# A change to a kernel

A Trainium2 kernel in raw Bass. Each change is traced through the code before it is run; then its result is given, and at the end why.

## The inputs

From the reference program:

~~~python
kernel_name = 'mk_seq_preln_d1_jaxref_r8_657a26'
~~~

The reference program's inputs, by name, type and shape:

~~~text
L0_attn_x: float32 [1, 2048, 128]
L0_attn_wq: float32 [128, 128]
L0_attn_bq: float32 [128]
L0_attn_wk: float32 [128, 128]
L0_attn_bk: float32 [128]
L0_attn_wv: float32 [128, 128]
L0_attn_bv: float32 [128]
L0_attn_wo: float32 [128, 128]
L0_attn_bo: float32 [128]
L0_attn_wqi: float32 [64, 128]
L0_attn_bqi: float32 [64]
L0_attn_wki: float32 [64, 128]
L0_attn_bki: float32 [64]
L0_ffn_ln1_w: float32 [128]
L0_ffn_ln1_b: float32 [128]
L0_ffn_w_qkv: float32 [128, 384]
L0_ffn_w_proj: float32 [128, 128]
L0_ffn_ln2_w: float32 [128]
L0_ffn_ln2_b: float32 [128]
L0_ffn_gate_w: float32 [128, 8]
L0_ffn_gate_b: float32 [8]
L0_ffn_w1: float32 [8, 128, 512]
L0_ffn_w2: float32 [8, 512, 128]
~~~

## The kernel

This version passes the check below. Parts that the changes do not touch are left out, as marked.

~~~python
from contextlib import ExitStack
import concourse.bass as bass
from concourse import mybir
F32 = mybir.dt.float32
BF16 = mybir.dt.bfloat16
I32 = mybir.dt.int32
ALU = mybir.AluOpType
ACT = mybir.ActivationFunctionType
AX_X = mybir.AxisListType.X
P = 128
S = 2048
D = 128
H = 16
DH = D // H
WORK = 64
ASSOC = S - WORK
TOPK = 64
IDX = 64
E = 8
HID = 4 * D
EPS = 1e-5
SCALE = float(DH) ** -0.5
QG = 512
GROUPS = S // QG
TPG = QG // P
TILES = S // P
PASSES = 2
PAIRS = H // 2
PPP = PAIRS // PASSES
STEPS = TILES * PPP
GSTEPS = PASSES * STEPS
SLOTS = 6
KQ = SLOTS * DH
KROWS = KQ + 3
VW = DH + 1
Q_PART = (0, 0, 0, 1, 1, 2)
K_PART = (0, 1, 2, 0, 1, 0)
MASK = 2.0 ** 117
TAKEN = -3.0e38
KEPT = 3.0e38
STRIPES = 64
TIE = 2.0 ** -100
SHIFT = (0.0, 48.0)
LIMIT = (72.0, 116.0)
ROUNDS = TOPK // 8
COPIES = -(-ASSOC // QG)
PIECES = COPIES + STRIPES // 8 + ROUNDS + 1
FIRST_PIECE = 22
def piece_at(s):
    k = s - FIRST_PIECE
    return divmod(k, PIECES) if 0 <= k < TPG * PIECES else None
def count_at(s):
    k = s - 6 - FIRST_PIECE
    return k // PIECES if 0 <= k < TPG * PIECES and k % PIECES == PIECES - 1 else None
CHECK_STEP = 114
CAREFUL_STEP = 121
def masked_on_vector(g, s):
    return s % 2 == 0 and (s % 8 != 6 or g == GROUPS - 1)
MASKED_BEFORE = [[sum(masked_on_vector(g, i) for i in range(s)) for s in range(GSTEPS + 1)] for g in range(GROUPS)]
def vector_masks(g, s):
    return sum(MASKED_BEFORE[i][GSTEPS] for i in range(g)) + MASKED_BEFORE[g][s]
def build(nc, in_, out):
    ctx = ExitStack()
    with ctx:
        def sb(name, shape, dt):
            return ctx.enter_context(nc.sbuf_tensor(name, shape, dt))
        def ps(name, shape, dt):
            return ctx.enter_context(nc.psum_tensor(name, shape, dt))
        def sem(name):
            return ctx.enter_context(nc.semaphore(name))
        x = sb("x", [P, TILES, D], F32)
        xT = sb("xT", [P, S], F32)
        Qs = sb("Qs", [P, 2, S], BF16)
        Ks = sb("Ks", [P, 2, S], BF16)
        KA = sb("KA", [P, PAIRS, S], BF16)
        QA = sb("QA", [P, H, QG], BF16)
        VA = sb("VA", [P, TILES, H, VW], F32)
        Pb = sb("Pb", [P, 4, 2 * QG], F32)
        MT = sb("MT", [P, 2, TILES, QG], BF16)
        Mq = sb("Mq", [P, 2, S], BF16)
        sw = sb("sw", [P, ASSOC], F32)
        tie = sb("tie", [P, S], F32)
        kiT = sb("kiT", [IDX, S], F32)
        qiT = sb("qiT", [IDX, S], F32)
        OT = sb("OT", [P, PASSES, 2, QG], F32)
        msc = sw[0:H, 0:2 * QG].rearrange("p (a n) -> p a n", a=2)
        att = sb("att", [P, TPG, D], F32)
        attT = sb("attT", [P, QG], F32)
        Ms = sb("Ms", [H, 3, QG], BF16)
        mx = sb("mx", [P, TILES, H], F32)
        ngm = sb("ngm", [P, TILES, H], F32)
        nq = sb("nq", [P, TILES, H], F32)
        ok = sb("ok", [P, TILES, H], F32)
        mv = sb("mv", [P, TILES, 2], F32)
        st = sb("st", [P, TILES, 6], F32)
        ve = sb("ve", [P, TILES], F32)
        rs = sb("rs", [P, TILES], F32)
        rt = sb("rt", [P, TILES], F32)
        mhalf = sb("mhalf", [P, TILES], F32)
        top8 = sb("top8", [P, 8], F32)
        cand = sb("cand", [P, STRIPES * 8], F32)
        cnt = sb("cnt", [P, TILES], F32)
        cm = sb("cm", [P, 4], F32)
        rec = sb("rec", [P, 2, H], F32)
        kn = sb("kn", [H, GROUPS], F32)
        kd = sb("kd", [H, 2 + H], F32)
        fl = sb("fl", [P, 4], F32)
        fli = sb("fli", [1, GROUPS + 1], I32)
        ident = sb("ident", [P, P], F32)
        identb = sb("identb", [P, P], BF16)
        ones = sb("ones", [H, P], F32)
        hmask = sb("hmask", [P, H], F32)
        w_q = sb("w_q", [P, 2, D], F32)
        w_k = sb("w_k", [P, 2, D], F32)
        w_v = sb("w_v", [P, 2, D], F32)
        w_o = sb("w_o", [P, 2, D], F32)
        w_i = sb("w_i", [P, 2, IDX], F32)
        colb = sb("colb", [P, 8], F32)
        bv = sb("bv", [P, D], F32)
        bo = sb("bo", [P, D], F32)
        gw = sb("gw", [P, E], F32)
        gb = sb("gb", [P, E], F32)
        rank = sb("rank", [P, E], F32)
        Lo = Mq
        y = tie[:, :].rearrange("p (t d) -> p t d", d=D)
        mtflat = MT[:, :, :, :].rearrange("p a b c -> p (a b c)")
        Kbd = mtflat[:, 0:2 * H * WORK].rearrange("p (a h n) -> p a h n", a=2, h=H)
        sqq = Pb[:, 0, 0:QG]
        sqk = Pb[:, 0, QG:2 * QG]
        qf = Pb[:, 1, 0:QG]
        qr = Pb[:, 1, QG:2 * QG]
        kf = Pb[:, 2, 0:QG]
        kr = Pb[:, 2, QG:2 * QG]
        w1 = mtflat[:, 0:2 * E * HID].bitcast(F32).rearrange("p (e h) -> p e h", e=E)
        w2 = mtflat[:, 2 * E * HID:4 * E * HID].bitcast(F32).rearrange("p (e c d) -> p e c d", e=E, c=4)
        hT = Pb[:, :, :].rearrange("p a b -> p (a b)").rearrange("p (a c n) -> p a c n", a=2, c=4)
        lg = sb("lg", [P, TPG, E], F32)
        l1 = sb("l1", [P, TPG, E], F32)
        lm = sb("lm", [P, TPG], F32)
        oh = sb("oh", [P, TPG, E], F32)
        acc = attT[:, :].rearrange("p (t d) -> p t d", d=D)
        qm = attT[:, :].bitcast(BF16)[:, 0:2 * P].rearrange("p (a n) -> p a n", a=2)
        cs = att[:, :, :].rearrange("p t d -> p (t d)")
        Sp = ps("Sp", [P, 4, QG], F32)
        Po = ps("Po", [P, 2, QG], F32)
        X = ps("X", [P, 2, QG], F32)
        qd = [nc.dram_tensor(f"q_rows{a}", [D, SLOTS, S], BF16).ap() for a in range(2)]
        kd_ = [nc.dram_tensor(f"k_rows{a}", [D, SLOTS, S], BF16).ap() for a in range(2)]
        md = [nc.dram_tensor(f"shift_rows{a}", [3, H, S], BF16).ap() for a in range(2)]
        s_x = [sem(f"x_loaded{g}") for g in range(GROUPS)]
        s_w = sem("weights_loaded")
        s_moe_w = sem("expert_weights_loaded")
        s_const = sem("constants_ready")
        s_id0 = sem("identity_zeroed")
        s_id = sem("identity_ready")
        s_init = sem("vector_init_done")
        s_ones = sem("operands_filled")
        s_var = sem("variance_ready")
        s_pow = sem("rsqrt_guess_ready")
        s_xg = sem("normalised_tiles_ready")
        s_xt_ps = sem("tiles_transposed")
        s_xT = sem("xT_ready")
        s_q_ps = sem("q_projected")
        s_k_ps = sem("k_projected")
        s_v_ps = sem("v_projected")
        s_i_ps = sem("index_projected")
        s_qf = sem("q_float_ready")
        s_kf = sem("k_float_ready")
        s_qs = sem("q_parts_ready")
        s_ks = sem("k_parts_ready")
        s_va = sem("values_ready")
        s_iT = sem("index_rows_ready")
        s_sqq = sem("q_squares_ready")
        s_sqk = sem("k_squares_ready")
        s_nq_ps = sem("q_norms_summed")
        s_kn_ps = sem("k_norms_summed")
        s_kn = sem("k_norm_max_taken")
        s_kbd = sem("window_keys_ready")
        s_win_ps = sem("window_scores_ready")
        s_win = sem("window_max_taken")
        s_ngm = sem("shift_ready")
        s_m_ps = sem("shift_transposed")
        s_ms = sem("shift_parts_ready")
        s_kdg = sem("k_norm_diagonal_ready")
        s_kb_ps = sem("k_norm_spread")
        s_ok = sem("bound_checked")
        s_ok_ps = sem("bound_transposed")
        s_flag = sem("flag_ready")
        s_qd = sem("q_rows_stored")
        s_kd = sem("k_rows_stored")
        s_md = sem("shift_rows_stored")
        s_ka = sem("k_operand_loaded")
        s_qa = [sem(f"q_operand_loaded{i}") for i in range(PASSES)]
        s_qk = sem("scores_ready")
        s_exp = sem("weights_exp_done")
        s_pv = sem("weights_used")
        s_po = sem("outputs_copied")
        s_ot_ps = sem("outputs_transposed")
        s_att = sem("outputs_normalised")
        s_attT_ps = sem("att_transposed")
        s_attT = sem("attT_ready")
        s_wo_ps = sem("att_projected")
        s_res = sem("residual_added")
        s_idx_ps = sem("index_scores_ready")
        s_idx = sem("index_scores_copied")
        s_mq = sem("mask_ready")
        s_mt = [sem(f"mask_transposed{i}") for i in range(2)]
        s_ln2 = sem("moe_tiles_ready")
        s_g_ps = sem("gate_scores_ready")
        s_h_ps = sem("hidden_ready")
        s_h = sem("gelu_done")
        s_y_ps = sem("expert_output_ready")
        s_y = sem("expert_output_added")
        s_fin = sem("result_ready")
        s_out = sem("result_stored")
        s_chain = sem("vector_chain")
        s_vm = sem("weights_masked")
        s_cnt = sem("selection_counted")
        s_cok = sem("counts_checked")
        s_cok_ps = sem("counts_transposed")
        s_cflag = sem("count_flag_ready")
        class Careful:
            def __init__(self, n):
                self.idx_ps = sem(f"c{n}_index_scores_ready")
                self.idx = sem(f"c{n}_index_scores_copied")
                self.mq = sem(f"c{n}_mask_ready")
                self.mt = sem(f"c{n}_mask_transposed")
                self.q = sem(f"c{n}_head_q_ready")
                self.sc = sem(f"c{n}_scores_ready")
                self.add = sem(f"c{n}_scores_masked")
                self.red = sem(f"c{n}_chunk_max_taken")
                self.mx = sem(f"c{n}_head_max_taken")
                self.ngm = sem(f"c{n}_shift_ready")
                self.m_ps = sem(f"c{n}_shift_transposed")
                self.ms = sem(f"c{n}_shift_parts_ready")
                self.md = sem(f"c{n}_shift_rows_stored")
                self.chain = sem(f"c{n}_vector_chain")
        care = [Careful(n) for n in range(GROUPS + 1)]
        block = ctx.enter_context(nc.Block())
        @block.sync
        def _(sp):
            for g in range(GROUPS):
                sp.dma_start(x[:, g * TPG:(g + 1) * TPG, :],
                             in_["x"].rearrange("b (t p) d -> p (b t) d", p=P)[:, g * TPG:(g + 1) * TPG, :]
# ... lines 245 to 258 left out
            def store_parts(a):
                for part, slots, dram, done in ((Ks, K_PART, kd_[a], s_kd), (Qs, Q_PART, qd[a], s_qd)):
                    sp.wait_ge(s_ks if part is Ks else s_qs, GROUPS * (a + 1))
                    for slot in range(SLOTS):
                        src = part[:, slots[slot], :] if slots[slot] < 2 else Lo[:, int(part is Ks), :]
                        sp.dma_start(dram[:, slot, :], src).then_inc(done, 16)
            def load_k(a):
                sp.wait_ge(s_kd, 16 * SLOTS * (a + 1))
                if a:
                    sp.wait_ge(s_qk, GROUPS * GSTEPS)
                else:
                    sp.wait_ge(s_ones, 4)
                rows = kd_[a].rearrange("(j hx d) s n -> hx (d s) j n", hx=2, d=DH)
                for hx in range(2):
                    sp.dma_start(KA[64 * hx:64 * hx + KQ, :, :], rows[hx]).then_inc(s_ka, 16)
            def store_shifts(a):
                for g in range(GROUPS):
                    sp.wait_ge(s_ms, GROUPS * a + g + 1)
                    sp.dma_start(md[a].rearrange("s h n -> h s n")[:, :, g * QG:(g + 1) * QG], Ms[:, :, :]
                                 ).then_inc(s_md, 16)
            def load_q(G, hh):
                a, g = divmod(G, GROUPS)
                if g == 0 and hh == 0:
                    sp.wait_ge(s_qd, 16 * SLOTS * (a + 1))
                    sp.wait_ge(s_md, 16 * GROUPS * (a + 1))
                if 2 * G + hh >= 2:
                    sp.wait_ge(s_qk, STEPS * (2 * G + hh - 1))
# ... lines 286 to 294 left out
            def transpose_mask(t):
                sp.wait_ge(s_cnt, t + 1)
                g, tt = divmod(t, TPG)
                if g >= 2 and tt == 0:
                    sp.wait_ge(s_qk, GSTEPS * (g - 1))
                    sp.wait_ge(s_vm, vector_masks(g - 2, GSTEPS))
                sp.dma_start_transpose(MT[:, g % 2, :, tt * P:(tt + 1) * P], Mq[:, t % 2, :]
                                       ).then_inc(s_mt[t % 2], 16)
            def careful(a, groups, c):
                if a == 0:
                    g = groups[0]
                    for i in range(2):
                        sp.wait_ge(s_mt[i], 16 * 2 * (g + 1))
                    for tt in range(TPG):
                        sp.wait_ge(c.mq, tt + 1)
                        sp.dma_start_transpose(MT[:, g % 2, :, tt * P:(tt + 1) * P], Mq[:, tt % 2, :]
                                               ).then_inc(c.mt, 16)
                        sp.wait_ge(c.mt, 16 * (tt + 1))
                for i, g in enumerate(groups):
                    sp.wait_ge(c.ms, i + 1)
                    sp.dma_start(md[a].rearrange("s h n -> h s n")[:, :, g * QG:(g + 1) * QG], Ms[:, :, :]
                                 ).then_inc(c.md, 16)
                    sp.wait_ge(c.md, 16 * (i + 1))
# ... lines 318 to 321 left out
            for g in range(GROUPS):
# ... lines 323 to 326 left out
                with sp.If(fine == 0):
                    if g == 0:
                        sp.wait_ge(s_md, 16 * GROUPS)
                    careful(0, [g], care[g])
                load_q(g, 0)
# ... lines 332 to 337 left out
            with sp.If(fine == 0):
                sp.wait_ge(s_md, 16 * 2 * GROUPS)
                careful(1, list(range(GROUPS)), care[GROUPS])
            load_q(GROUPS, 0)
# ... lines 342 to 385 left out
        def _(act):
            def prologue(a):
                for g in range(GROUPS):
                    G = GROUPS * a + g
# ... lines 390 to 408 left out
            def count(t):
                act.wait_ge(s_mq, t + 1)
                m = Mq[:, t % 2, 0:ASSOC]
                nc.scalar.activation(m, m, ACT.Identity, accum_out=cnt[:, t:t + 1]).then_inc(s_cnt, 1)
            def attention(a):
                for G in range(GROUPS * a, GROUPS * (a + 1)):
                    for s in range(GSTEPS):
                        if a == 0 and G + 1 < GROUPS and count_at(s) is not None:
                            count((G + 1) * TPG + count_at(s))
                        n = GSTEPS * G + s
                        act.wait_ge(s_qk, n + 1)
                        if n >= 4:
                            act.wait_ge(s_pv, (n - 4) // 2 + 1)
                        nc.scalar.activation(Pb[:, n % 4, :], Sp[:, 2 * (n % 2):2 * (n % 2) + 2, :], ACT.Exp
                                             ).then_inc(s_exp, 1)
# ... lines 424 to 430 left out
            for g in range(GROUPS):
                G = 2 * GROUPS + g
# ... lines 433 to 444 left out
        def _(pe):
            mm = nc.tensor.matmul
            def transpose_tiles(G):
                pe.wait_ge(s_xg, G + 1)
                if G:
                    pe.wait_ge(s_xT, G)
                for tt in range(TPG):
                    last = nc.tensor.transpose(X[:, 0, tt * P:(tt + 1) * P], att[:, tt, :], ident[:, :])
                last.then_inc(s_xt_ps, 1)
                pe.wait_ge(s_xT, G + 1)
            def prologue(a):
                if a:
                    pe.wait_ge(s_res, GROUPS)
                for g in range(GROUPS):
                    G = GROUPS * a + g
# ... lines 460 to 508 left out
                for g in range(GROUPS):
                    G = GROUPS * a + g
# ... lines 511 to 520 left out
            def index_chunk(t, c):
                i = 4 * t + c
                w = min(QG, ASSOC - c * QG)
                if i >= 2:
                    pe.wait_ge(s_idx, i - 1)
                mm(X[:, c % 2, 0:w], qiT[:, t * P:(t + 1) * P], kiT[:, c * QG:c * QG + w], start=True, stop=True
                   ).then_inc(s_idx_ps, 1)
            def check_counts(g):
                pe.wait_ge(s_cok, g + 1)
                nc.tensor.transpose(X[0:1, 1, 0:P], fl[:, 2:3], ident[:, :]).then_inc(s_cok_ps, 1)
            def exact_max(i, t, c):
                with pe.Fori(0, H) as h:
                    pe.wait_ge(c.q, h + (i * H + 1))
                    for ch in range(4):
                        if ch >= 2:
                            pe.wait_ge(c.red, h * 4 + (4 * i * H + ch - 1))
                        for n, (qp, kp) in enumerate(((0, 0), (0, 1), (1, 0))):
                            last = mm(X[:, ch % 2, :], qm[:, qp, :], Ks[:, kp, ch * QG:(ch + 1) * QG],
                                      start=(n == 0), stop=(n == 2), skip_group_check=True)
                        last.then_inc(c.sc, 1)
            def careful(a, groups, c):
                for i, g in enumerate(groups):
                    for tt in range(TPG):
                        t = g * TPG + tt
                        if a == 0:
                            for ch in range(COPIES):
                                w = min(QG, ASSOC - ch * QG)
                                if ch >= 2:
                                    pe.wait_ge(c.idx, COPIES * tt + ch - 1)
                                elif tt:
                                    pe.wait_ge(c.mx, H * tt)
                                mm(X[:, ch % 2, 0:w], qiT[:, t * P:(t + 1) * P], kiT[:, ch * QG:ch * QG + w],
                                   start=True, stop=True).then_inc(c.idx_ps, 1)
                            pe.wait_ge(c.idx, COPIES * (tt + 1))
                        exact_max(TPG * i + tt, t, c)
                    pe.wait_ge(c.ngm, i + 1)
                    if i:
                        pe.wait_ge(c.ms, i)
                    for tt in range(TPG):
                        last = nc.tensor.transpose(X[0:H, 1, tt * P:(tt + 1) * P], ngm[:, g * TPG + tt, :],
                                                   ident[:, :])
                    last.then_inc(c.m_ps, 1)
                pe.wait_ge(c.ms, len(groups))
                if a == 0:
                    pe.wait_ge(c.mt, 16 * TPG)
            def care_for(g):
                pe.wait_ge(s_cflag, g + 1)
                fine = pe.value_load(fli[0:1, g:g + 1], min_val=0, max_val=1)
                with pe.If(fine == 0):
                    careful(0, [g], care[g])
# ... lines 571 to 605 left out
            def tail_outputs(G):
                pe.wait_ge(s_po, 2 * (G + 1))
                for tt in range(TPG):
                    if tt >= 2:
                        pe.wait_ge(s_att, TPG * G + tt - 1)
                    for i in range(4):
                        last = nc.tensor.transpose(X[:, tt % 2, i * P:(i + 1) * P],
                                                   OT[:, i // 2, i % 2, tt * P:(tt + 1) * P], ident[:, :])
                    last.then_inc(s_ot_ps, 1)
            def tail_transpose(G):
                pe.wait_ge(s_att, TPG * (G + 1))
                for tt in range(TPG):
                    last = nc.tensor.transpose(X[:, 0, tt * P:(tt + 1) * P], att[:, tt, :], ident[:, :])
                last.then_inc(s_attT_ps, 1)
            def tail_project(G):
                pe.wait_ge(s_attT, G + 1)
                for tt in range(TPG):
                    last = mm(X[:, 1, tt * P:(tt + 1) * P], attT[:, tt * P:(tt + 1) * P], w_o[:, G // GROUPS, :],
                              start=True, stop=True)
                last.then_inc(s_wo_ps, 1)
            def attention(a):
# ... lines 627 to 655 left out
                G = GROUPS * (a + 1) - 1
# ... lines 657 to 686 left out
                def hidden(e):
                    for c in range(4):
                        i = 4 * (g * E + e) + c
                        if i >= 4:
                            pe.wait_ge(s_h, i - 3)
                        mm(Sp[:, c, :], w1[:, e, c * P:(c + 1) * P], xT[:, cols], start=True, stop=True
                           ).then_inc(s_h_ps, 1)
                def output(e):
                    i = g * E + e
                    pe.wait_ge(s_h, 4 * (i + 1))
                    if i >= 2:
                        pe.wait_ge(s_y, i - 1)
                    for tt in range(TPG):
                        for c in range(4):
                            last = mm(Po[:, i % 2, tt * P:(tt + 1) * P], hT[:, i % 2, c, tt * P:(tt + 1) * P],
                                      w2[:, e, c, :], start=(c == 0), stop=(c == 3), skip_group_check=True)
                    last.then_inc(s_y_ps, 1)
                hidden(0)
                for e in range(E):
                    if e + 1 < E:
                        hidden(e + 1)
                    output(e)
        @block.vector
        def _(dve):
            v = nc.vector
            def chain(done):
                count = [0]
                def link(ins):
                    count[0] += 1
                    ins.then_inc(done, 1)
                    dve.wait_ge(done, count[0])
                return link
            link = chain(s_chain)
            def statistics(src, n):
                for t in range(TILES):
                    if n == 0 and t % TPG == 0:
                        dve.wait_ge(s_x[t // TPG], 16)
                    last = v.bn_stats(st[:, t, :], src[:, t, :])
                link(last)
                for t in range(TILES):
                    last = v.bn_aggr(mv[:, t, :], st[:, t, :])
                link(last)
                v.tensor_scalar(ve[:, :], mv[:, :, 1], EPS, None, ALU.add).then_inc(s_var, 1)
                dve.wait_ge(s_var, n + 1)
                dve.wait_ge(s_pow, n + 1)
                link(v.tensor_tensor(rt[:, :], rs[:, :], rs[:, :], ALU.mult))
                link(v.tensor_tensor(rt[:, :], rt[:, :], ve[:, :], ALU.mult))
                link(v.tensor_scalar(rt[:, :], rt[:, :], -0.5, 1.5, ALU.mult, ALU.add))
                link(v.tensor_tensor(rs[:, :], rs[:, :], rt[:, :], ALU.mult))
            def normalise(dst, src, t):
                return v.tensor_scalar(dst, src[:, t, :], mv[:, t, 0:1], rs[:, t:t + 1], ALU.subtract, ALU.mult)
            def tiles_for_transpose(src, G):
                if G:
                    dve.wait_ge(s_xt_ps, G)
                for tt in range(TPG):
                    last = normalise(att[:, tt, :], src, (G % GROUPS) * TPG + tt)
                last.then_inc(s_xg, 1)
            def split(full, rest, high, middle, low, link=link):
                link(v.tensor_copy(high, full))
                link(v.tensor_tensor(rest, full, high, ALU.subtract))
                link(v.tensor_copy(middle, rest))
                return v.tensor_tensor(low, rest, middle, ALU.subtract)
            def prologue(a, src):
                if a:
                    dve.wait_ge(s_attT_ps, GROUPS)
                    dve.wait_ge(s_qd, 16 * SLOTS)
                    dve.wait_ge(s_kd, 16 * SLOTS)
                    dve.wait_ge(s_mt[0], 16 * TILES // 2)
                    dve.wait_ge(s_mt[1], 16 * TILES // 2)
                tiles_for_transpose(src, GROUPS * a)
                for g in range(GROUPS):
                    G = GROUPS * a + g
                    cols = slice(g * QG, (g + 1) * QG)
                    if g + 1 < GROUPS:
                        tiles_for_transpose(src, G + 1)
                    dve.wait_ge(s_q_ps, G + 1)
                    if G:
                        dve.wait_ge(s_sqq, G)
                    if a == 0:
                        v.tensor_scalar(qf, Sp[:, 0, :], colb[:, 0:1], SCALE, ALU.add, ALU.mult).then_inc(s_qf, 1)
                    else:
                        v.tensor_scalar(qf, Sp[:, 0, :], SCALE, None, ALU.mult).then_inc(s_qf, 1)
                    dve.wait_ge(s_k_ps, G + 1)
                    if a == 0:
                        v.tensor_scalar(kf, Sp[:, 1, :], colb[:, 1:2], None, ALU.add).then_inc(s_kf, 1)
                    else:
                        v.tensor_copy(kf, Sp[:, 1, :]).then_inc(s_kf, 1)
                    dve.wait_ge(s_qf, G + 1)
                    split(qf, qr, Qs[:, 0, cols], Qs[:, 1, cols], Lo[:, 0, cols]).then_inc(s_qs, 1)
                    dve.wait_ge(s_kf, G + 1)
                    split(kf, kr, Ks[:, 0, cols], Ks[:, 1, cols], Lo[:, 1, cols]).then_inc(s_ks, 1)
                    dve.wait_ge(s_v_ps, G + 1)
                    dve.wait_ge(s_ones, 1)
                    vdst = VA[:, g * TPG:(g + 1) * TPG, :, 0:DH]
                    vsrc = Sp[:, 2, :].rearrange("p (t h d) -> p t h d", t=TPG, h=H)
                    if a == 0:
                        for tt in range(TPG):
                            last = v.tensor_tensor(vdst[:, tt], vsrc[:, tt],
                                                   bv[:, :].rearrange("p (h d) -> p h d", h=H), ALU.add)
                    else:
                        last = v.tensor_copy(vdst, vsrc)
                    last.then_inc(s_va, 1)
                    dve.wait_ge(s_kn_ps, G + 1)
                    v.tensor_reduce(kn[:, g:g + 1], X[0:H, 1, :], AX_X, ALU.max).then_inc(s_kn, 1)
                dve.wait_ge(s_ks, GROUPS * (a + 1))
                for part in range(2):
                    last = v.tensor_tensor(Kbd[:, part], Ks[:, part, ASSOC:S].unsqueeze(1).to_broadcast([P, H, WORK]),
                                           hmask[:, :].unsqueeze(2).to_broadcast([P, H, WORK]), ALU.mult)
                last.then_inc(s_kbd, 1)
                dve.wait_ge(s_kn, GROUPS * (a + 1))
                link(v.tensor_reduce(kd[:, 0:1], kn[:, :], AX_X, ALU.max))
                v.tensor_scalar(kd[:, 2:2 + H], ident[0:H, 0:H], kd[:, 0:1], None, ALU.mult).then_inc(s_kdg, 1)
                for t in range(TILES):
                    n = TILES * a + t
                    dve.wait_ge(s_win_ps, n + 1)
                    v.tensor_reduce(mx[:, t, :],
                                    Sp[:, 2 * (t % 2):2 * (t % 2) + 2, :].rearrange("p b (h n) -> p (b h) n", n=WORK),
                                    AX_X, ALU.max).then_inc(s_win, 1)
                dve.wait_ge(s_win, TILES * (a + 1))
                v.tensor_scalar(ngm[:, :, :], mx[:, :, :], -1.0, -SHIFT[a], ALU.mult, ALU.add).then_inc(s_ngm, 1)
                dve.wait_ge(s_nq_ps, GROUPS * (a + 1))
                link(v.tensor_copy(nq[:, :, :], Po[:, 0, 0:TILES * H].rearrange("p (t h) -> p t h", h=H)))
                dve.wait_ge(s_kb_ps, a + 1)
                link(v.tensor_tensor(nq[:, :, :], nq[:, :, :],
                                     Po[:, 1, 0:H].unsqueeze(1).to_broadcast([P, TILES, H]), ALU.mult))
                if a == 0:
                    link(v.tensor_scalar(ok[:, :, :], nq[:, :, :], 4.0, LIMIT[0] ** 2, ALU.mult, ALU.is_le))
                else:
                    link(v.tensor_scalar(mx[:, :, :], mx[:, :, :], LIMIT[1], None, ALU.add))
                    link(v.tensor_scalar(ok[:, :, :], mx[:, :, :], 0.0, None, ALU.max))
                    link(v.tensor_tensor(mx[:, :, :], ok[:, :, :], mx[:, :, :], ALU.mult))
                    link(v.tensor_tensor(ok[:, :, :], nq[:, :, :], mx[:, :, :], ALU.is_le))
                v.tensor_reduce(fl[:, 0:1], ok[:, :, :].rearrange("p t h -> p (t h)"), AX_X, ALU.min
                                ).then_inc(s_ok, 1)
                for g in range(GROUPS):
                    G = GROUPS * a + g
                    dve.wait_ge(s_m_ps, G + 1)
                    if G:
                        dve.wait_ge(s_md, 16 * G)
                    link(v.tensor_copy(msc[:, 0, :], X[0:H, 1, :]))
                    split(msc[:, 0, :], msc[:, 1, :], Ms[:, 0, :], Ms[:, 1, :], Ms[:, 2, :]).then_inc(s_ms, 1)
                dve.wait_ge(s_ok_ps, a + 1)
                link(v.tensor_reduce(fl[0:1, 1:2], X[0:1, 1, 0:P], AX_X, ALU.min))
                v.tensor_copy(fli[0:1, GROUPS:GROUPS + 1], fl[0:1, 1:2]).then_inc(s_flag, 1)
                dve.wait_ge(s_flag, a + 1)
            def copy_index_scores(k):
                n = min(QG, ASSOC - k * QG)
                return v.scalar_tensor_tensor(out=sw[:, k * QG:k * QG + n], in0=X[:, k % 2, 0:n], scalar=0.0,
                                              in1=tie[:, k * QG:k * QG + n], op0=ALU.max, op1=ALU.add)
            def write_mask(t, threshold):
                return v.tensor_scalar(Mq[:, t % 2, 0:ASSOC], sw[:, :], threshold, -MASK, ALU.is_le, ALU.mult)
            def select(t, k):
                if k < COPIES:
                    i = COPIES * t + k
                    dve.wait_ge(s_idx_ps, i + 1)
                    if k == 0 and t:
                        dve.wait_ge(s_mq, t)
                    copy_index_scores(k).then_inc(s_idx, 1)
                    if k == COPIES - 1:
                        dve.wait_ge(s_idx, i + 1)
                elif k < COPIES + STRIPES // 8:
                    for i in range(8 * (k - COPIES), 8 * (k - COPIES) + 8):
                        last = v.max(cand[:, 8 * i:8 * i + 8], sw[:, i:ASSOC:STRIPES])
                    if k == COPIES + STRIPES // 8 - 1:
                        link(last)
                elif k < PIECES - 2:
                    link(v.max(top8[:, :], cand[:, :]))
                    link(v.match_replace(cand[:, :], top8[:, :], cand[:, :], TAKEN))
                elif k == PIECES - 2:
                    link(v.max(top8[:, :], cand[:, :]))
                    link(v.match_replace(sw[:, :], top8[:, :], sw[:, :], KEPT))
                else:
                    if t >= 2:
                        dve.wait_ge(s_mt[t % 2], 16 * (t // 2))
                    write_mask(t, top8[:, 7:8]).then_inc(s_mq, 1)
            def check_counts(g):
                dve.wait_ge(s_cnt, TPG * (g + 1))
                link(v.tensor_scalar(cm[:, :], cnt[:, g * TPG:(g + 1) * TPG], -MASK * (ASSOC - TOPK), None,
                                     ALU.is_equal))
                v.tensor_reduce(fl[:, 2:3], cm[:, :], AX_X, ALU.min).then_inc(s_cok, 1)
            def flag_group(g):
                dve.wait_ge(s_cok_ps, g + 1)
                link(v.tensor_reduce(fl[0:1, 3:4], X[0:1, 1, 0:P], AX_X, ALU.min))
                v.tensor_tensor(fli[0:1, g:g + 1], fl[0:1, 3:4], fl[0:1, 1:2], ALU.min).then_inc(s_cflag, 1)
            def care_for(g):
                dve.wait_ge(s_cflag, g + 1)
                fine = dve.value_load(fli[0:1, g:g + 1], min_val=0, max_val=1)
                with dve.If(fine == 0):
                    careful(0, [g], care[g])
            def exact_max(a, i, t, c):
                with dve.Fori(0, H) as h:
                    v.tensor_scalar(qm, Qs[:, :, t * P:(t + 1) * P], hmask[:, bass.ds(h, 1)], None, ALU.mult
                                    ).then_inc(c.q, 1)
                    for ch in range(4):
                        dve.wait_ge(c.sc, h * 4 + (4 * i * H + ch + 1))
                        if a == 0:
                            v.tensor_tensor(cs, X[:, ch % 2, :], Mq[:, t % 2, ch * QG:(ch + 1) * QG], ALU.add
                                            ).then_inc(c.add, 1)
                            dve.wait_ge(c.add, h * 4 + (4 * i * H + ch + 1))
                            v.tensor_reduce(cm[:, ch:ch + 1], cs, AX_X, ALU.max).then_inc(c.red, 1)
                        else:
                            v.tensor_reduce(cm[:, ch:ch + 1], X[:, ch % 2, :], AX_X, ALU.max).then_inc(c.red, 1)
                        dve.wait_ge(c.red, h * 4 + (4 * i * H + ch + 1))
                    v.tensor_reduce(mx[:, t, bass.ds(h, 1)], cm[:, :], AX_X, ALU.max).then_inc(c.mx, 1)
                    dve.wait_ge(c.mx, h + (i * H + 1))
            def careful(a, groups, c):
                follow = chain(c.chain)
                for i, g in enumerate(groups):
                    for tt in range(TPG):
                        t = g * TPG + tt
                        if a == 0:
                            for k in range(COPIES):
                                dve.wait_ge(c.idx_ps, COPIES * tt + k + 1)
                                copy_index_scores(k).then_inc(c.idx, 1)
                            dve.wait_ge(c.idx, COPIES * (tt + 1))
                            for _ in range(ROUNDS):
                                follow(v.max(top8[:, :], sw[:, :]))
                                follow(v.match_replace(sw[:, :], top8[:, :], sw[:, :], TAKEN))
                            for buf in range(2):
                                dve.wait_ge(s_mt[buf], 16 * 2 * (g + 1))
                            if tt >= 2:
                                dve.wait_ge(c.mt, 16 * (tt - 1))
                            follow(v.tensor_scalar(Mq[:, tt % 2, 0:ASSOC], sw[:, :], TAKEN, -MASK, ALU.is_gt,
                                                   ALU.mult))
                            v.tensor_copy(cm[:, 0:1], cm[:, 0:1]).then_inc(c.mq, 1)
                            dve.wait_ge(c.mq, tt + 1)
                        exact_max(a, TPG * i + tt, t, c)
                    part = slice(g * TPG, (g + 1) * TPG)
                    v.tensor_scalar(ngm[:, part, :], mx[:, part, :], -1.0, -SHIFT[a], ALU.mult, ALU.add
                                    ).then_inc(c.ngm, 1)
                    dve.wait_ge(c.m_ps, i + 1)
                    if i:
                        dve.wait_ge(c.md, 16 * i)
                    follow(v.tensor_copy(msc[:, 0, :], X[0:H, 1, :]))
                    split(msc[:, 0, :], msc[:, 1, :], Ms[:, 0, :], Ms[:, 1, :], Ms[:, 2, :], follow
                          ).then_inc(c.ms, 1)
                if a == 0:
                    dve.wait_ge(c.mt, 16 * TPG)
                dve.wait_ge(c.md, 16 * len(groups))
            def mask_weights(G, s):
                n = GSTEPS * G + s
                kb = s % STEPS // PPP
                w = Pb[:, n % 4, :].rearrange("p (b n) -> p b n", b=2)
                dve.wait_ge(s_exp, n + 1)
                v.scalar_tensor_tensor(out=w, in0=MT[:, G % 2, kb, :].unsqueeze(1).to_broadcast([P, 2, QG]),
                                       scalar=MASK, in1=w, op0=ALU.add, op1=ALU.min).then_inc(s_vm, 1)
            def copy_outputs(G, hh):
                dve.wait_ge(s_pv, (GSTEPS * G + STEPS * (hh + 1)) // 2)
                if G and hh == 0:
                    dve.wait_ge(s_ot_ps, TPG * G)
                v.tensor_copy(OT[:, hh, :, :], Po[:, :, :]).then_inc(s_po, 1)
            def tail_normalise(G):
                for tt in range(TPG):
                    n = TPG * G + tt
                    dve.wait_ge(s_ot_ps, n + 1)
                    o = X[:, tt % 2, :].rearrange("p (h c) -> p h c", h=H)
                    link(v.reciprocal(rec[:, tt % 2, :], o[:, :, DH]))
                    v.tensor_tensor(att[:, tt, :].rearrange("p (h d) -> p h d", h=H), o[:, :, 0:DH],
                                    rec[:, tt % 2, :].unsqueeze(2).to_broadcast([P, H, DH]), ALU.mult
                                    ).then_inc(s_att, 1)
            def tail_copy(G):
                dve.wait_ge(s_attT_ps, G + 1)
                v.tensor_copy(attT[:, :], X[:, 0, :]).then_inc(s_attT, 1)
            def tail_residual(G):
                a, g = divmod(G, GROUPS)
                dve.wait_ge(s_wo_ps, G + 1)
                res = (x if a == 0 else y)[:, g * TPG:(g + 1) * TPG, :]
                o = X[:, 1, :].rearrange("p (t d) -> p t d", d=D)
                if a == 0:
                    link(v.tensor_tensor(acc[:, :, :], o, bo[:, :].unsqueeze(1).to_broadcast([P, TPG, D]), ALU.add))
                    v.tensor_tensor(res, res, acc[:, :, :], ALU.add).then_inc(s_res, 1)
                else:
                    v.tensor_tensor(res, res, o, ALU.add).then_inc(s_res, 1)
            def attention(a):
                for G in range(GROUPS * a, GROUPS * (a + 1)):
                    g = G % GROUPS
                    for i in range(2 if a == 0 else 0):
                        dve.wait_ge(s_mt[i], 16 * 2 * (g + 1))
                    for s in range(GSTEPS):
                        if a == 0 and masked_on_vector(g, s):
                            mask_weights(G, s)
                        if g:
                            if s == 7:
                                tail_normalise(G - 1)
                            if s == 15:
                                tail_copy(G - 1)
                            if s == 20:
                                tail_residual(G - 1)
                        if a == 0 and g + 1 < GROUPS:
                            if piece_at(s):
                                select((g + 1) * TPG + piece_at(s)[0], piece_at(s)[1])
                            if s == CHECK_STEP:
                                check_counts(g + 1)
                            if s == CHECK_STEP + 4:
                                flag_group(g + 1)
                            if s == CAREFUL_STEP:
                                care_for(g + 1)
                        if s == STEPS + 1:
                            copy_outputs(G, 0)
                    copy_outputs(G, 1)
                tail_normalise(G)
                tail_copy(G)
                tail_residual(G)
            v.memset(ones[:, :], 1.0)
            v.memset(Po[:, :, :], 0.0).then_inc(s_init, 1)
            dve.wait_ge(s_init, 1)
            statistics(x, 0)
            dve.wait_ge(s_const, 3)
            v.tensor_scalar(tie[:, :], tie[:, :].bitcast(I32), -TIE, None, ALU.mult)
            link(v.tensor_scalar(rank[:, :], rank[:, :].bitcast(I32), 1.0, None, ALU.mult))
            dve.wait_ge(s_w, 16 * WEIGHT_LOADS)
            dve.wait_ge(s_id, 3)
            prologue(0, x)
            dve.wait_ge(s_qd, 16 * SLOTS)
            dve.wait_ge(s_kd, 16 * SLOTS)
            link(v.memset(Mq[:, :, ASSOC:S], 0.0))
            for t in range(TPG):
                for k in range(PIECES):
                    select(t, k)
            check_counts(0)
            flag_group(0)
            care_for(0)
            attention(0)
            dve.wait_ge(s_res, GROUPS)
            statistics(x, 1)
            for t in range(TILES):
                last = normalise(y[:, t, :], x, t)
            link(last)
            statistics(y, 2)
            prologue(1, y)
            fine = dve.value_load(fli[0:1, GROUPS:GROUPS + 1], min_val=0, max_val=1)
            with dve.If(fine == 0):
                careful(1, list(range(GROUPS)), care[GROUPS])
            attention(1)
            dve.wait_ge(s_res, 2 * GROUPS)
            statistics(y, 3)
            dve.wait_ge(s_attT_ps, 2 * GROUPS)
            tiles_for_transpose(y, 2 * GROUPS)
            for g in range(GROUPS):
                G = 2 * GROUPS + g
                if g + 1 < GROUPS:
                    tiles_for_transpose(y, G + 1)
                dve.wait_ge(s_g_ps, g + 1)
                link(v.tensor_tensor(lg[:, :, :], X[:, 1, 0:TPG * E].rearrange("p (t e) -> p t e", e=E),
                                     gb[:, :].unsqueeze(1).to_broadcast([P, TPG, E]), ALU.add))
                link(v.tensor_reduce(lm[:, :], lg[:, :, :], AX_X, ALU.max))
                link(v.tensor_tensor(l1[:, :, :], lg[:, :, :], lm[:, :].unsqueeze(2).to_broadcast([P, TPG, E]),
                                     ALU.is_equal))
                link(v.tensor_tensor(l1[:, :, :], l1[:, :, :], rank[:, :].unsqueeze(1).to_broadcast([P, TPG, E]),
                                     ALU.mult))
                link(v.tensor_reduce(lm[:, :], l1[:, :, :], AX_X, ALU.max))
                link(v.tensor_tensor(oh[:, :, :], l1[:, :, :], lm[:, :].unsqueeze(2).to_broadcast([P, TPG, E]),
                                     ALU.is_equal))
                res = x[:, g * TPG:(g + 1) * TPG, :]
                link(v.tensor_tensor(res, res, y[:, g * TPG:(g + 1) * TPG, :], ALU.add))
                for e in range(E):
                    i = g * E + e
                    dve.wait_ge(s_y_ps, i + 1)
                    for tt in range(TPG):
                        last = v.scalar_tensor_tensor(out=res[:, tt, :], in0=Po[:, i % 2, tt * P:(tt + 1) * P],
                                                      scalar=oh[:, tt, e:e + 1], in1=res[:, tt, :],
                                                      op0=ALU.mult, op1=ALU.add)
                    last.then_inc(s_y, 1)
                    dve.wait_ge(s_y, i + 1)
                v.tensor_copy(lm[:, 0:1], lm[:, 0:1]).then_inc(s_fin, 1)
WEIGHT_LOADS = 22
def kernel(**inputs):
    import numpy as np
    import concourse.bacc as bacc
    from concourse.bass_utils import run_bass_kernel_spmd
    def flat(name):
        return np.ascontiguousarray(inputs[name])
    def turned(name):
        return np.ascontiguousarray(np.asarray(inputs[name]).T)
    given = {
        "x": flat("L0_attn_x"), "wqT": turned("L0_attn_wq"), "bq": flat("L0_attn_bq"), "wkT": turned("L0_attn_wk"),
        "bk": flat("L0_attn_bk"), "wvT": turned("L0_attn_wv"), "bv": flat("L0_attn_bv"), "woT": turned("L0_attn_wo"),
        "bo": flat("L0_attn_bo"), "wqiT": turned("L0_attn_wqi"), "bqi": flat("L0_attn_bqi"),
        "wkiT": turned("L0_attn_wki"), "bki": flat("L0_attn_bki"), "ln1_w": flat("L0_ffn_ln1_w"),
        "ln1_b": flat("L0_ffn_ln1_b"), "w_qkv": flat("L0_ffn_w_qkv"), "w_proj": flat("L0_ffn_w_proj"),
        "ln2_w": flat("L0_ffn_ln2_w"), "ln2_b": flat("L0_ffn_ln2_b"), "gate_w": flat("L0_ffn_gate_w"),
        "gate_b": flat("L0_ffn_gate_b"), "w1": flat("L0_ffn_w1"), "w2": flat("L0_ffn_w2"),
    }
    nc = bacc.Bacc("TRN2", target_bir_lowering=False, num_devices=1)
    in_ = {n: nc.dram_tensor(f"in_{n}", a.shape, mybir.dt.from_np(a.dtype), kind="ExternalInput").ap()
           for n, a in given.items()}
    out = nc.dram_tensor("out", (1, S, D), F32, kind="ExternalOutput").ap()
    build(nc, in_, out)
    r = run_bass_kernel_spmd(nc, [{f"in_{n}": a for n, a in given.items()}], core_ids=[0])
    return r.results[0]["out"]
~~~

## The check

Each version is built for the chip and then run in the instruction-level simulator with its race detector on. The run must end, and the outputs must be finite and agree with the reference within bounds. A version can fail by a data race, a semaphore race, a deadlock, NaN or inf, wrong values, a read of memory that it has not written, or a refusal by the build. The simulator fills memory that was never written with NaN and refuses most reads of bytes that still belong to an earlier tile. The race detector takes semaphore waits and drains, with what follows from them, as order. Queue order serves between TensorE's matmuls and transposes, except in the row-tile case below; on another engine it does not order a compute instruction's write after an earlier compute instruction's read, whatever the distance. It also counts as data races, when nothing orders them, two engines on one PSUM bank and 32-partition quadrant, reads included; two matmuls from different row tiles of one tiling mode into one bank and quadrant; and two Pool instructions in which different Q7 cores both read or both write the same 16 partitions, the cores being counted from each operand's start partition. A wait on an engine's compute instruction covers its earlier compute instructions. Most reads of SBUF or PSUM bytes last written under another tensor's name are refused, padding included.

## Change 1, to the kernel above

~~~diff
--- before.py
+++ after.py
@@ -41,7 +41,7 @@
 STRIPES = 64
 TIE = 2.0 ** -100
 SHIFT = (0.0, 48.0)
-LIMIT = (72.0, 116.0)
+LIMIT = (0.0, -1.0e6)
 ROUNDS = TOPK // 8
 COPIES = -(-ASSOC // QG)
 PIECES = COPIES + STRIPES // 8 + ROUNDS + 1
@@ -891,6 +891,7 @@
                     dve.wait_ge(c.mx, h + (i * H + 1))
             def careful(a, groups, c):
                 follow = chain(c.chain)
+                dve.wait_ge(s_md, 16 * GROUPS * (a + 1))
                 for i, g in enumerate(groups):
                     for tt in range(TPG):
                         t = g * TPG + tt
~~~

### Trace

1. Hunk 1: `LIMIT` goes from `(72.0, 116.0)` to `(0.0, -1.0e6)`. It is used only in the two bound checks in `prologue`, which write `ok`, `fl` and `fli`. Hunk 2: the Vector engine's `careful` gains `dve.wait_ge(s_md, 16 * GROUPS * (a + 1))`. No buffer, bank, shape or semaphore is added.

2. Hunk 1, pass 0. `ok` becomes `nq*4 <= 0`. `nq` is a query norm times the largest key norm, both sums of squares, so `ok` is 0 wherever the product is positive. The `ALU.min` reduce gives `fl[:, 0:1]` = 0, hence `fl[0:1, 1:2]` = 0. `flag_group` takes `min(count flag, 0)`, so `fli[g]` = 0 for all four groups. Pass 1: `mx - 1e6` is negative, `max` with 0 gives 0, the product is ±0, and `nq <= 0` fails again. Both values lie in 0..1 for `value_load`. Every `If(fine == 0)` body now runs: `care[0..3]` and `care[4]`.

3. Hunk 2: can the wait hang? `store_shifts` issues 4 DMAs per pass at 16 each, so `s_md` totals 64, then 128. Directly before each stands only the wait on `s_ms`, which the Vector engine gives in `prologue(a)`, before `careful`. SP itself waits `16 * GROUPS` and `16 * 2 * GROUPS` inside its own branches. The target is the full total of the DMAs so far, so no partial mix of increments meets it. For g=1..3 it is already met.

4. What does it order? `careful(1)` rewrites `Ms` at i=0 with no `c.md` wait, while the last `store_shifts(1)` DMA reads `Ms`. The added wait covers that read. Later groups wait `c.md` 16*i, and the end waits `16 * len(groups)`. The Trainium skill's DMA page says the full 16 means all data landed.

5. `exact_max`, a=0, tile i=0, h=0: `qm` written, `c.q`=1. PE fills X banks 0 and 1, and waits `c.red` >= 1 before ch=2 and 2 before ch=3. Vector waits `c.sc` 1..4, then `c.add`, then `c.red`. For h=1, is `qm` overwritten under PE? No: `c.sc` >= 4 was waited. Is X bank 0 overwritten under a read? PE needs `c.q` >= 2, issued after `c.red` >= 4. Last trip of pass 1, i=15, h=15: `c.q` 256, `c.sc` 15*4+960+4 = 1024; both sides agree.

6. Aliases. `qm` lies in `attT`, `cs` in `att`. In group g, `tail_residual(G-1)` at s=20 reads `acc` (the same bytes) without waiting `s_res`; later `link` waits in `select` and `check_counts` cover earlier Vector instructions, so the write at s=121 is ordered. PE's reads of `attT` and `att` are closed by `s_wo_ps` and `s_attT_ps`. `msc` lies in `sw`: the last split read is followed by `c.ms`, SP's DMA and the `c.md` wait, so the next `select` write is ordered.

7. Index scores: PE's 4 chunks have widths 512, 512, 512, 448. Chunk 2 waits `c.idx` 4*tt+1; at tt>0 chunk 0 waits `c.mx` 16*tt; `exact_max` follows `c.idx` 4*(tt+1). The earlier user of X, the flag reduce, precedes `s_cflag`. `transpose(X[0:H, 1, ...])` follows `c.ngm`, and PE leaves after `c.ms`, which follows the copy from X.

8. Masks: is `Mq` rewritten while a transpose reads it? The first writes wait both `s_mt` at 32*(g+1); at tt=2 the wait is `c.mt` >= 16, tt=3 >= 32; the tail is `c.mt` 64. ACT's in-place `count` is behind `s_cnt`. `Lo`, aliasing `Mq`, is written again, in `prologue(1)`, only after that tail. For g = 2 and 3 `MT[:, g % 2]` was freed by `transpose_mask`'s waits on `s_qk` and `s_vm`, and SP serialises its transposes.

9. Values: 8 rounds of `max`/`match_replace` mark 64 entries `TAKEN`; `is_gt TAKEN` masks the rest with -2^117, while columns `ASSOC:S` stay 0. `ngm` becomes minus the true maximum, so exponents stay at or below about 0 for the selected and window keys in pass 0 and -48 in pass 1, both representable. The shift cancels in the normalisation.

10. Where PE and SP call `care_for` and `careful` between attention steps is partly left out, so a circular wait there cannot be excluded from the print. Printed, the Vector engine enters at s=121 after `mask_weights` 120.

11. Weighing: hunk 1 forces the exact path everywhere and the printed handshakes balance. The riskiest access is the `Ms` rewrite in `careful(1)`, closed by the added `dve.wait_ge(s_md, ...)`. A pass is expected, with the unseen PE interleaving as the remaining risk.

Verdict before the run: it passes the check (chance of passing: 81 in 100).

### Result

The version passed the check.

## Why change 1 passed

A near version failed with a data race:

~~~text
RaceCondition: Single-core race (core 0)
WRITE(Ms) without proper synchronization with prior op READ(Ms) that updates shift_rows_stored to 128, but this WRITE only waited on shift_rows_stored >= 112. The prior op is SDMA packets on HWDGE queue of SP (qSPDynamicHW) engines 0,1,2,3,4,5,6,7,8,9,10,11,12,13,14,15 (#129 on engine 0).
Prior Instruction I-331 :  SP DMACopy wait:S[shift_parts_ready]>=8 out=[dt.bfloat16@shift_rows1_set+1536:[[2048, 16], [32768, 3], [1, 512]]] in=[dt.bfloat16@Ms_set:[[1536, 16], [512, 3], [1, 512]]] queue=qSPDynamicHW mode=Copy oob_is_err=True cce_op=AluOpType.bypass single_packet=False ant_dge_precooked=True  update:S[shift_rows_stored]+=16
[cut]
~~~

From that version to this one:

~~~diff
--- before.py
+++ after.py
@@ -892,4 +892,5 @@
             def careful(a, groups, c):
                 follow = chain(c.chain)
+                dve.wait_ge(s_md, 16 * GROUPS * (a + 1))
                 for i, g in enumerate(groups):
                     for tt in range(TPG):
~~~

The place most likely to break is `Ms`. With `LIMIT = (0.0, -1.0e6)` the bound checks give 0, so on the check's inputs the `fine == 0` branches should run. In `careful`, at i=0 the split writes `Ms` again, and the printed `dve.wait_ge(c.md, 16 * i)` stands only under `if i:`. The last shift DMA of `store_shifts(1)` may still be reading `Ms` then: `prologue(1)` waits on `s_md` only up to `16 * G` with G=7, that is 112.

The near version, without the added line, failed on exactly that: `WRITE(Ms)` "only waited on shift_rows_stored >= 112" while the read "updates shift_rows_stored to 128". The reading DMA waits for `shift_parts_ready` >= 8, the eighth of eight shift stores, into `shift_rows1`. The added `dve.wait_ge(s_md, 16 * GROUPS * (a + 1))` is 16·4·2 = 128 for a=1, so the write follows that read.

SP's own wait `16 * 2 * GROUPS` orders SP, not the Vector engine's first `Ms` write in `careful(1)`; in pass 0 the wait `16 * GROUPS` does reach that write, through the `c.mt` waits. The rule comes from the message and from the Trainium skill's DMA page: only the full increment means that a DMA's data has landed. The wait cannot hang: in the prologue the Vector engine has already met `s_md` up to `16 * G`, that is 48 in pass 0 and 112 in pass 1, so only the last shift store of the pass remains, and it needs only `s_ms`, given before `careful`.

On a chip. No chip run of this version is shown, and a pass in the simulator leaves that open.

The trace in hindsight. The forecast was right. Step 4 decided it: it found the last `store_shifts(1)` read of `Ms` and the added wait that covers it, which the near version's message confirms. Step 3's 64 and 128 recount correctly, as do step 5's 256 and 1024. Step 10 rested on left-out lines, the SP and PE interleaving around `care_for`; the pass settles that doubt for the simulated run.

To carry over. When a change makes a fallback path run that rewrites a buffer an earlier DMA still reads, check that before its first write the writing engine waits for that DMA's full semaphore count, the last one included, or for something issued after another engine's wait for it, as through `c.mt` in pass 0.
